# A change to a kernel

A Trainium2 kernel in Tile. Each change is traced through the code before it is run; then its result is given, and at the end why.

## The inputs

The reference program's inputs, by name, type and shape:

~~~text
x: float32 [8, 256, 32, 32]
L0_conv_ln_w: float32 [4, 256]
L0_conv_ln_b: float32 [4, 256]
L0_conv_in_proj_w: float32 [4, 1024, 256]
L0_conv_conv_w: float32 [4, 512, 4]
L0_conv_conv_b: float32 [4, 512]
L0_conv_x_proj_w: float32 [4, 48, 512]
L0_conv_dt_proj_w: float32 [4, 512, 16]
L0_conv_dt_proj_b: float32 [4, 512]
L0_conv_A_log: float32 [4, 512, 16]
L0_conv_D: float32 [4, 512]
L0_conv_out_proj_w: float32 [4, 256, 512]
L0_conv_se_w1: float32 [64, 256]
L0_conv_se_b1: float32 [64]
L0_conv_se_w2: float32 [256, 64]
L0_conv_se_b2: float32 [256]
L0_conv_bn_w: float32 [256]
L0_conv_bn_b: float32 [256]
L1_conv_w_proj: float32 [256, 768]
L1_conv_b_proj: float32 [768]
L1_conv_w_out: float32 [256, 256]
L1_conv_b_out: float32 [256]
L2_conv_Wq: float32 [256, 256]
L2_conv_bq: float32 [256]
L2_conv_Wk: float32 [256, 256]
L2_conv_bk: float32 [256]
L2_conv_Wv: float32 [256, 256]
L2_conv_bv: float32 [256]
L2_conv_gamma: float32 [1]
L3_conv_Wq: float32 [256, 256]
L3_conv_bq: float32 [256]
L3_conv_Wk: float32 [256, 256]
L3_conv_bk: float32 [256]
L3_conv_Wv: float32 [256, 256]
L3_conv_bv: float32 [256]
L3_conv_Wo: float32 [256, 256]
L3_conv_bo: float32 [256]
~~~

## The kernel

This version passes the check below.

~~~python
import math
from contextlib import ExitStack
from itertools import chain
import numpy as np
import concourse.bass as bass
import concourse.tile as tile
from concourse import mybir
from concourse._compat import with_exitstack
from concourse.masks import make_identity
F32 = mybir.dt.float32
AF = mybir.ActivationFunctionType
ALU = mybir.AluOpType
AX = mybir.AxisListType
PSUM = bass.MemoryType.PSUM
DRAM = bass.MemoryType.DRAM
P = 128
B, C, HW = 8, 256, 1024
CT = C // P
T = 512
NCH = HW // T
NL, DI, DS, DTR, K = 4, 512, 16, 16, 4
DT = DI // P
NG = 2
TT = HW // P
H = P // 2
NB = T // P
NGR = DS // NG
X_B, X_C, XP = 32, 96, 112
V_CW, V_CB, V_DB, V_AL, V_D, V_LW, V_LB, V_N = 0, 16, 20, 24, 88, 92, 94, 96
G_SEB2, G_BNW, G_BNB, G_BQ1, G_BK1, G_BO1, G_BQ2, G_BK2, G_BQ3, G_BK3, G_BO3, G_N = range(0, 24, 2)
def mamba_phase(tc, ctx, a, spill, ident, gvec, stats):
    nc = tc.nc
    cst = ctx.enter_context(tc.tile_pool(name="m_cst", bufs=1))
    wp = ctx.enter_context(tc.tile_pool(name="m_w", bufs=1))
    wk1 = ctx.enter_context(tc.tile_pool(name="m_wk1", bufs=1))
    wk2 = ctx.enter_context(tc.tile_pool(name="m_wk2", bufs=2))
    wk5 = ctx.enter_context(tc.tile_pool(name="m_wk5", bufs=5))
    wk3 = ctx.enter_context(tc.tile_pool(name="m_wk3", bufs=3))
    dgp = ctx.enter_context(tc.tile_pool(name="m_dg", bufs=NGR + 3))
    dap = ctx.enter_context(tc.tile_pool(name="m_da", bufs=8))
    drp = ctx.enter_context(tc.tile_pool(name="m_dr", bufs=3, space=DRAM))
    ps_b = ctx.enter_context(tc.tile_pool(name="m_psb", bufs=2, space=PSUM))
    ps_y = ctx.enter_context(tc.tile_pool(name="m_psy", bufs=1, space=PSUM))
    ps_m = ctx.enter_context(tc.tile_pool(name="m_psm", bufs=2, space=PSUM))
    mean_w = cst.tile([P, P], F32, name="mean_w")
    nc.gpsimd.memset(mean_w, 1.0 / C)
    eps = cst.tile([P, 1], F32, name="eps")
    nc.gpsimd.memset(eps, 1e-5)
    twin = cst.tile([P, H], F32, name="twin")
    for r in range(2):
        nc.vector.tensor_copy(twin[r * H:(r + 1) * H, :], ident[r * H:(r + 1) * H, r * H:(r + 1) * H])
    se1 = cst.tile([P, CT, 64], F32, name="se1")
    nc.sync.dma_start(se1, a["se_w1"])
    se2 = cst.tile([64, C], F32, name="se2")
    nc.sync.dma_start(se2, a["se_w2"])
    seb1 = cst.tile([64, 1], F32, name="seb1")
    nc.sync.dma_start(seb1, a["se_b1"])
    def weights(l):
        w = {}
        v = w["vec"] = wp.tile([P, V_N], F32, name=f"vec{l}", tag="vec", bufs=2)
        nc.sync.dma_start(v, a["m_vec"][l])
        w["in"] = wp.tile([P, CT, 2 * DI], F32, name=f"win{l}", tag="win")
        nc.sync.dma_start(w["in"], a["m_in"][l])
        w["x"] = wp.tile([P, DT, XP], F32, name=f"wx{l}", tag="wx")
        nc.sync.dma_start(w["x"], a["m_x"][l])
        w["dt"] = wp.tile([H + DTR, DI], F32, name=f"wdt{l}", tag="wdt")
        for r in range(2):
            nc.sync.dma_start(w["dt"][r * H:r * H + DTR, :], a["m_dt"][l])
        w["A"] = wp.tile([P, DT * DS], F32, name=f"A{l}", tag="A", bufs=2)
        nc.scalar.activation(w["A"], v[:, V_AL:V_AL + DT * DS], AF.Exp)
        nc.vector.tensor_scalar_mul(w["A"], w["A"], -1.0)
        w["cd"] = wp.tile([P, DT * K, H], F32, name=f"cd{l}", tag="cd")
        for j in range(DT * K):
            nc.gpsimd.tensor_scalar_mul(w["cd"][:, j, :], twin, v[:, V_CW + j:V_CW + j + 1])
        w["dd"] = wp.tile([P, DT, H], F32, name=f"dd{l}", tag="dd", bufs=2)
        for j in range(DT):
            nc.gpsimd.tensor_scalar_mul(w["dd"][:, j, :], twin, v[:, V_D + j:V_D + j + 1])
        ps = ps_m.tile([P, T], F32, name=f"pib{l}", tag="mm")
        for e in range(2 * DT):
            for k in range(CT):
                nc.tensor.matmul(ps[:, e:e + 1], lhsT=w["in"][:, k, e * P:(e + 1) * P], rhs=v[:, V_LB + k:V_LB + k + 1],
                                 start=(k == 0), stop=(k == CT - 1))
        w["ib"] = wp.tile([P, 2 * DT], F32, name=f"ib{l}", tag="ib")
        nc.vector.tensor_copy(w["ib"], ps[:, :2 * DT])
        for k in range(CT):
            nc.vector.tensor_scalar_mul(w["in"][:, k, :], w["in"][:, k, :], v[:, V_LW + k:V_LW + k + 1])
        return w
    def out_weights(l, w):
        w["out"] = wp.tile([P, DT, C], F32, name=f"wo{l}", tag="wo")
        nc.sync.dma_start(w["out"], a["m_out"][l])
    def exp_ln_table():
        tc.keep_in_program_order(nc.scalar.preload_act_table_set("natural_log_exp_and_others"))
    def tokens(t):
        return t.rearrange("p (b h t) -> p h b t", h=2, b=NB)
    def halves(t):
        return t.rearrange("p (h b t) -> p h b t", h=2, b=NB)
    def inward(s):
        l, u, b, c, st = s["l"], s["name"], s["b"], s["c"], s["st"]
        w = s["w"] = layers[l]
        x = load_x(s, "x")
        pmu = ps_m.tile([P, T], F32, name=f"pmu{u}", tag="mm")
        for k in range(CT):
            nc.tensor.matmul(pmu, lhsT=mean_w, rhs=x[:, k, :], start=(k == 0), stop=(k == CT - 1))
        xn = wk1.tile([P, CT, T], F32, name=f"xn{u}", tag="xn")
        nc.vector.tensor_tensor(xn, x, pmu.unsqueeze(1).to_broadcast([P, CT, T]), ALU.subtract)
        sq = wk1.tile([P, CT, T], F32, name=f"sq{u}", tag="sq")
        nc.scalar.activation(sq, xn, AF.Square)
        yield
        pvar = ps_m.tile([P, T], F32, name=f"pvar{u}", tag="mm")
        for k in range(CT):
            nc.tensor.matmul(pvar, lhsT=mean_w, rhs=sq[:, k, :], start=(k == 0), stop=(k == CT - 1))
        rstd = sq[:, 0, :]
        nc.scalar.activation(rstd, pvar, AF.Ln, bias=eps)
        nc.scalar.activation(rstd, rstd, AF.Exp, scale=-0.5)
        nc.vector.tensor_tensor(xn, xn, rstd.unsqueeze(1).to_broadcast([P, CT, T]), ALU.mult)
        yield
        def in_proj(e):
            ps = ps_m.tile([P, T], F32, name=f"pin{u}_{e}", tag="mm")
            for k in range(CT):
                nc.tensor.matmul(ps, lhsT=w["in"][:, k, e * P:(e + 1) * P], rhs=xn[:, k, :],
                                 start=(k == 0), stop=(k == CT - 1))
            return ps
        if c == 0:
            st["tail"] = [wk2.tile([P, 2, K - 1], F32, name=f"tail{u}_{q}", tag=f"tail{q}") for q in range(DT // 2)]
        s["xin"] = []
        for q in range(DT // 2):
            xr = wk1.tile([P, 2, K - 1 + T], F32, name=f"xr{u}_{q}", tag="xr")
            if c == 0:
                nc.gpsimd.memset(xr[:, :, 0:K - 1], 0.0)
            else:
                nc.gpsimd.tensor_copy(xr[:, :, 0:K - 1], st["tail"][q])
            for e in range(2):
                j = 2 * q + e
                ps = in_proj(j)
                nc.scalar.activation(xr[:, e, K - 1:], ps, AF.Identity, bias=w["ib"][:, j:j + 1])
                yield
            pcs = [ps_m.tile([P, T], F32, name=f"pc{u}_{q}_{r}", tag="mm") for r in range(2)]
            for k in range(K):
                for r in range(2):
                    for e in range(2):
                        j = 2 * q + e
                        nc.tensor.matmul(pcs[r][e * H:(e + 1) * H, :], lhsT=w["cd"][r * H:(r + 1) * H, j * K + k, :],
                                         rhs=xr[r * H:(r + 1) * H, e, k:k + T], start=(k == 0), stop=(k == K - 1))
            xin = wk5.tile([P, 2, T], F32, name=f"xin{u}_{q}", tag="xin")
            for r in range(2):
                nc.scalar.activation(xin[:, r, :], pcs[r], AF.Identity, bias=w["vec"][:, V_CB + 2 * q + r:V_CB + 2 * q + r + 1])
            s["xin"].append(xin)
            if c == 0:
                nc.gpsimd.tensor_copy(st["tail"][q], xr[:, :, T:T + K - 1])
            yield
        sz = s["sz"] = wk3.tile([P, DT, T], F32, name=f"sz{u}", tag="sz")
        for e in range(DT):
            ps = in_proj(DT + e)
            nc.scalar.activation(sz[:, e, :], ps, AF.Identity, bias=w["ib"][:, DT + e:DT + e + 1])
            if e < DT - 1:
                yield
        for q in range(DT // 2):
            nc.scalar.activation(s["xin"][q], s["xin"][q], AF.Silu)
        nc.scalar.activation(sz, sz, AF.Silu)
        exp_ln_table()
        if s["last"] and l + 1 < NL:
            more_weights(l + 1)
        yield
    def onward(s):
        w, u, xin = s["w"], s["name"], s["xin"]
        def col(i):
            return w["vec"][:, i:i + 1]
        pp = ps_m.tile([P, T], F32, name=f"pp{u}", tag="mm")
        for i in range(DT):
            nc.tensor.matmul(pp[:XP, :], lhsT=w["x"][:, i, :], rhs=xin[i // 2][:, i % 2, :], start=(i == 0), stop=(i == DT - 1))
        proj = wk1.tile([XP, T], F32, name=f"proj{u}", tag="proj")
        nc.scalar.copy(tokens(proj), halves(pp[:XP, :]))
        cd = s["cd"] = drp.tile([DS, T], F32, name=f"cdr{u}", tag="cdr")
        for h in range(2):
            nc.sync.dma_start(halves(cd)[:, h], tokens(proj[X_C:X_C + DS, :])[:, h])
        yield
        pb = ps_m.tile([P, NB, DS], F32, name=f"pb{u}", tag="mm")
        for k in range(NB):
            nc.tensor.transpose(pb[:, k, :], proj[X_B:X_B + DS, k * P:(k + 1) * P], ident[X_B:X_B + DS, X_B:X_B + DS])
        bt = s["bt"] = wk2.tile([P, NB, DS], F32, name=f"bt{u}", tag="bt")
        nc.scalar.copy(bt, pb)
        s["dt"], s["dtxT"], s["dg"] = [], [], []
        for q in range(DT // 2):
            dt = wk3.tile([P, 2, T], F32, name=f"dt{u}_{q}", tag="dt")
            s["dt"].append(dt)
            e = wk1.tile([P, 2, T], F32, name=f"e{u}_{q}", tag="e")
            for r in range(2):
                i = 2 * q + r
                pd = ps_m.tile([P, T], F32, name=f"pd{u}_{i}", tag="mm")
                nc.tensor.matmul(pd, lhsT=w["dt"][r * H:r * H + DTR, i * P:(i + 1) * P], rhs=tokens(proj[r * H:r * H + DTR, :]),
                                 start=True, stop=True)
                nc.scalar.activation(e[:, r, :], pd, AF.Abs, bias=col(V_DB + i))
                nc.scalar.activation(dt[:, r, :], pd, AF.Relu, bias=col(V_DB + i))
            nc.scalar.activation(e, e, AF.Exp, scale=-1.0)
            yield
            one = wk1.tile([P, 2, T], F32, name=f"one{u}_{q}", tag="dtx")
            nc.scalar.activation(one, e, AF.Identity, bias=1.0)
            ln = wk1.tile([P, 2, T], F32, name=f"ln{u}_{q}", tag="sq")
            nc.scalar.activation(ln, one, AF.Ln)
            nc.vector.scalar_tensor_tensor(e, one, 1.0, e, ALU.subtract, ALU.subtract)
            nc.vector.tensor_tensor(dt, dt, e, ALU.subtract)
            nc.vector.tensor_tensor(dt, dt, ln, ALU.add)
            yield
        for q in range(DT // 2):
            dtx = wk1.tile([P, 2, T], F32, name=f"dtx{u}_{q}", tag="dtx")
            for i in range(2):
                nc.gpsimd.tensor_tensor(tokens(dtx[:, i, :]), halves(s["dt"][q][:, i, :]), halves(xin[q][:, i, :]), ALU.mult)
            dtxT = wk3.tile([P, 2, NB, P], F32, name=f"dtxT{u}_{q}", tag="dtxT")
            s["dtxT"].append(dtxT)
            yield
            for i in range(2):
                pt = ps_m.tile([P, NB, P], F32, name=f"pt{u}_{q}_{i}", tag="mm")
                for k in range(NB):
                    nc.tensor.transpose(pt[:, k, :], dtx[:, i, k * P:(k + 1) * P], ident)
                nc.scalar.copy(dtxT[:, i, :, :], pt)
            yield
    def diagonal(s):
        g, bt = len(s["dg"]), s["bt"]
        dg = dgp.tile([P, NB, H, NG], F32, name=f"dg{s['name']}_{g}", tag="dg")
        nc.gpsimd.tensor_tensor(dg, twin.unsqueeze(1).unsqueeze(3).to_broadcast([P, NB, H, NG]),
                                bt[:, :, NG * g:NG * (g + 1)].unsqueeze(2).to_broadcast([P, NB, H, NG]), ALU.mult)
        s["dg"].append(dg)
    def load_x(s, what):
        x = wk2.tile([P, CT, T], F32, name=f"{what}{s['name']}", tag="x")
        b, c = s["b"], s["c"]
        src = a["x"][b].rearrange("(k p) t -> p k t", p=P)[:, :, c * T:(c + 1) * T] if s["l"] == 0 else spill[b][c]
        nc.sync.dma_start(x, src)
        return x
    def outward(s):
        w, u, b, c, st = s["w"], s["name"], s["b"], s["c"], s["st"]
        x = load_x(s, "xo")
        for m in range(CT):
            po = ps_m.tile([P, T], F32, name=f"po{u}_{m}", tag="mm")
            for i in range(DT):
                nc.tensor.matmul(po, lhsT=w["out"][:, i, m * P:(m + 1) * P], rhs=s["sz"][:, i, :],
                                 start=(i == 0), stop=(i == DT - 1))
                if i == 1:
                    yield
            nc.vector.tensor_tensor(x[:, m, :], po, x[:, m, :], ALU.add)
            if m == 0:
                yield
        nc.sync.dma_start(spill[b][c], x)
        if s["l"] < NL - 1:
            return
        if c == 0:
            st["sm"] = wk2.tile([P, NCH, CT], F32, name=f"sm{b}", tag="sm")
        nc.vector.tensor_reduce(st["sm"][:, c, :], x, AX.X, ALU.add)
        yield
        if c < NCH - 1:
            return
        p1 = ps_m.tile([P, T], F32, name=f"se1_{b}", tag="mm")
        for k in range(CT * NCH):
            nc.tensor.matmul(p1[:64, 0:1], lhsT=se1[:, k % CT, :], rhs=st["sm"][:, k // CT, k % CT:k % CT + 1],
                             start=(k == 0), stop=(k == CT * NCH - 1))
        g1 = wk2.tile([64, 1], F32, name=f"g1_{b}", tag="g1")
        nc.scalar.activation(g1, p1[:64, 0:1], AF.Relu, scale=1.0 / HW, bias=seb1)
        yield
        p2 = ps_m.tile([P, T], F32, name=f"se2_{b}", tag="mm")
        for m in range(CT):
            nc.tensor.matmul(p2[:, m:m + 1], lhsT=se2[:, m * P:(m + 1) * P], rhs=g1, start=True, stop=True)
        g2 = wk2.tile([P, CT], F32, name=f"g2_{b}", tag="g2")
        nc.vector.tensor_tensor(g2, p2[:, :CT], gvec[:, G_SEB2:G_SEB2 + CT], ALU.add)
        nc.scalar.activation(g2, g2, AF.Sigmoid)
        exp_ln_table()
        yield
        for h in range(NCH):
            y = x if h == c else wk1.tile([P, CT, T], F32, name=f"sx{b}_{h}", tag="dtx")
            if h != c:
                nc.sync.dma_start(y, spill[b][h])
            r = wk1.tile([P, CT, T], F32, name=f"res{b}_{h}", tag="e")
            nc.sync.dma_start(r, a["x"][b].rearrange("(k p) t -> p k t", p=P)[:, :, h * T:(h + 1) * T])
            for m in range(CT):
                nc.vector.scalar_tensor_tensor(y[:, m, :], y[:, m, :], g2[:, m:m + 1], r[:, m, :], ALU.mult, ALU.add)
                nc.vector.bn_stats(stats[:, m, (b * NCH + h) * 6:(b * NCH + h + 1) * 6], y[:, m, :])
            nc.sync.dma_start(spill[b][h], y)
            yield
    def forced(s, q, g, i):
        bx = ps_b.tile([P, T, NG], F32, name=f"bx{s['name']}_{q}_{g}_{i}", tag="bx")
        for k in range(NB):
            for h in range(2):
                for r in range(2):
                    t = h * (T // 2) + k * H
                    nc.tensor.matmul(bx[r * H:(r + 1) * H, t:t + H, :], lhsT=s["dtxT"][q][h * H:(h + 1) * H, i, k, r * H:(r + 1) * H],
                                     rhs=s["dg"][g][h * H:(h + 1) * H, k, :, :], start=True, stop=True)
        return bx
    def decays(s, q, g):
        das = []
        for i in range(2):
            for j in range(NG):
                da = dap.tile([P, T], F32, name=f"da{s['name']}_{q}_{g}_{i}_{j}", tag="da")
                nn = (2 * q + i) * DS + NG * g + j
                nc.scalar.activation(da, s["dt"][q][:, i, :], AF.Exp, scale=s["w"]["A"][:, nn:nn + 1])
                das.append(da)
        return das
    def summed(s, q, g, j, h):
        if g == 0 and j == 0:
            s["y"] = [ps_y.tile([P, T], F32, name=f"y{s['name']}_{q}_{r}", tag=f"y{r}") for r in range(2)]
            for r in range(2):
                for i in range(2):
                    nc.tensor.matmul(s["y"][r][i * H:(i + 1) * H, :], lhsT=s["w"]["dd"][r * H:(r + 1) * H, 2 * q + i, :],
                                     rhs=s["xin"][q][r * H:(r + 1) * H, i, :], start=True, stop=False)
        for r in range(2):
            for i in range(2):
                nc.tensor.matmul(s["y"][r][i * H:(i + 1) * H, :], lhsT=twin[r * H:(r + 1) * H, :], rhs=h[r * H:(r + 1) * H, i, j, :],
                                 start=False, stop=(g == NGR - 1 and j == NG - 1))
    def gate(s, q):
        for r in range(2):
            z = s["sz"][:, 2 * q + r, :]
            nc.vector.tensor_tensor(z, s["y"][r], z, ALU.mult)
    units = []
    for l in range(NL):
        for b in range(B):
            st = {}
            for c in range(NCH):
                units.append({"l": l, "b": b, "c": c, "st": st, "name": f"{l}_{b}_{c}", "last": (b, c) == (B - 1, NCH - 1)})
    steps = [(s, q, g) for s in units for q in range(DT // 2) for g in range(NGR)]
    per_unit = len(steps) // len(units)
    das, cts, hs = {}, {}, {}
    def ahead(i):
        if i >= len(steps):
            return
        s, q, g = steps[i]
        ct = cts[i] = wk3.tile([P, NG, T], F32, name=f"ct{s['name']}_{q}_{g}", tag="ct")
        nc.sync.dma_start(ct, s["cd"][NG * g:NG * (g + 1), :].partition_broadcast(P))
        das[i] = decays(s, q, g)
    def state(i, k, bx):
        s, q, g = steps[i]
        if k == 0:
            hs[i] = wk3.tile([P, 2, NG, T], F32, name=f"h{s['name']}_{q}_{g}", tag="h")
        c, st = s["c"], s["st"]
        if c == 0 and "h" not in st:
            st["h"] = wk2.tile([P, DT // 2, NGR, 2, NG], F32, name=f"hc{s['name']}", tag="hc")
        for j in range(NG):
            init = 0.0 if c == 0 else st["h"][:, q, g, k, j:j + 1]
            nc.vector.tensor_tensor_scan(hs[i][:, k, j, :], das[i][2 * k + j], bx[:, :, j], init, ALU.mult, ALU.add)
    def product(i):
        s, q, g = steps[i]
        h = hs[i]
        if s["c"] < NCH - 1:
            nc.scalar.copy(s["st"]["h"][:, q, g, :, :], h[:, :, :, T - 1])
        nc.gpsimd.tensor_tensor(h, h, cts.pop(i).unsqueeze(1).to_broadcast([P, 2, NG, T]), ALU.mult)
        del das[i]
    layers = []
    def more_weights(l):
        layers.append(weights(l))
    def run(what):
        for _ in what:
            pass
    more_weights(0)
    run(inward(units[0]))
    run(onward(units[0]))
    for _ in range(NGR):
        diagonal(units[0])
    run(inward(units[1]))
    out_weights(0, layers[0])
    LAG, AHEAD = 2, 2
    for i in range(AHEAD):
        ahead(i)
    AT = ((inward, 2, (0, 1, 2, 3, 5, 6, 8, 9, 11, 12, 13, 14)), (onward, 1, (1, 3, 5, 7, 8, 9, 10, 11, 12)),
          (outward, -1, (3, 4, 6, 7, 9, 10, 11, 12, 13)))
    DIAGONALS = (4, 5, 6, 10, 11, 12, 13, 14)
    side = {}
    for i in range(len(steps) + LAG):
        n, at = divmod(i, per_unit)
        if i < len(steps):
            ahead(i + AHEAD)
            bxs = [forced(*steps[i], k) for k in range(2)]
            for k in range(2):
                state(i, k, bxs[k])
            product(i)
        if i >= LAG:
            s, q, g = steps[i - LAG]
            for j in range(NG):
                summed(s, q, g, j, hs[i - LAG])
            del hs[i - LAG]
            if g == NGR - 1:
                gate(s, q)
        if n == len(units):
            continue
        for what, d, when in AT:
            if not 0 <= n + d < len(units) or at not in when:
                continue
            if at == when[0]:
                side[what] = what(units[n + d])
            next(side[what], None)
            if at == when[-1]:
                run(side.pop(what))
                if what == outward and "out" not in units[n]["w"]:
                    out_weights(units[n]["l"], units[n]["w"])
        if at in DIAGONALS and n + 1 < len(units):
            diagonal(units[n + 1])
    run(outward(units[-1]))
ATT_W = ("wq1", "wk1", "wv1", "wo1", "wq2", "wk2", "wv2", "wq3", "wk3", "wv3", "wo3")
def bn_scale(nc, cst, gvec, stats):
    eps = cst.tile([P, 1], F32, name="eps2")
    nc.gpsimd.memset(eps, 1e-5)
    mv = cst.tile([P, CT, 2], F32, name="mv")
    bsc = cst.tile([P, CT], F32, name="bsc")
    for m in range(CT):
        nc.vector.bn_aggr(mv[:, m, :], stats[:, m, :])
    nc.scalar.activation(bsc, mv[:, :, 1], AF.Ln, bias=eps)
    nc.scalar.activation(bsc, bsc, AF.Exp, scale=-0.5)
    nc.vector.tensor_tensor(bsc, bsc, gvec[:, G_BNW:G_BNW + CT], ALU.mult)
    return mv, bsc
LAG = {1: 3, 2: 2}
BESIDE = {(0, 1): 13, (1, 3): 49, (1, 1): 50, (3, 3): 16, (3, 0): 4}
def attention_phase(tc, ctx, a, spill, ident, gvec, stats, out, top):
    nc = tc.nc
    cst = ctx.enter_context(tc.tile_pool(name="f_cst", bufs=1))
    xp = ctx.enter_context(tc.tile_pool(name="f_x", bufs=4))
    qp = ctx.enter_context(tc.tile_pool(name="f_q", bufs=3))
    kp = ctx.enter_context(tc.tile_pool(name="f_k", bufs=2))
    pp = ctx.enter_context(tc.tile_pool(name="f_p", bufs=6))
    zp = ctx.enter_context(tc.tile_pool(name="f_z", bufs=3))
    l2 = ctx.enter_context(tc.tile_pool(name="f_l2", bufs=2))
    sp = ctx.enter_context(tc.tile_pool(name="f_s", bufs=2))
    ps_s = ctx.enter_context(tc.tile_pool(name="f_pss", bufs=2, space=PSUM))
    ps_o = ctx.enter_context(tc.tile_pool(name="f_pso", bufs=4, space=PSUM))
    def load(name, shape, src):
        t = cst.tile(shape, F32, name=name)
        nc.sync.dma_start(t, src)
        return t
    w = {k: load(k, [P, CT, C], a[k]) for k in ATT_W if k not in ("wq2", "wk2")}
    pe = load("pe", [P, CT, HW], a["pe"])
    bv = {n: load(f"bv{n}", [P, C], a[f"bv{n}"].partition_broadcast(P)) for n in (1, 2, 3)}
    gamma = load("gamma", [P, 1], a["gamma"].partition_broadcast(P))
    ones = cst.tile([P, 64], F32, name="ones")
    nc.gpsimd.memset(ones, 1.0)
    ok = cst.tile([P, T], F32, name="ok")
    nc.gpsimd.memset(ok, 1.0)
    mv, bsc = bn_scale(nc, cst, gvec, stats)
    def gcol(i):
        return gvec[:, i:i + 1]
    rows = [load(k, [P, CT, C], a[k]) for k in ("wq2_rows", "wk2_rows")]
    w["wq2"] = cst.tile([P, CT, C], F32, name="wqk2")
    bias2 = cst.tile([P, CT], F32, name="bias2")
    for m in range(CT):
        ps = ps_o.tile([P, T], F32, name=f"wqk2_{m}", tag="o")
        for k in range(CT):
            nc.tensor.matmul(ps[:, :C], lhsT=rows[0][:, k, m * P:(m + 1) * P], rhs=rows[1][:, k, :],
                             start=(k == 0), stop=(k == CT - 1))
        nc.vector.tensor_copy(w["wq2"][:, m, :], ps[:, :C])
        ps = ps_o.tile([P, T], F32, name=f"bias2_{m}", tag="o")
        for k in range(CT):
            nc.tensor.matmul(ps[:, :1], lhsT=rows[1][:, k, m * P:(m + 1) * P], rhs=gcol(G_BQ2 + k),
                             start=(k == 0), stop=(k == CT - 1))
        nc.vector.tensor_copy(bias2[:, m:m + 1], ps[:, :1])
    def project(name, wt, m, x, half):
        ps = ps_o.tile([P, T], F32, name=name, tag="o")
        for k in range(CT):
            nc.tensor.matmul(ps, lhsT=wt[:, k, m * P:(m + 1) * P], rhs=x[:, k, half * T:(half + 1) * T],
                             start=(k == 0), stop=(k == CT - 1))
        return ps
    def qkv(n, b, x, bq, bk, s):
        u = f"{n}_{b}"
        q = s["q"] = qp.tile([P, CT, HW], F32, name=f"fq{u}", tag="q")
        k = s["k"] = kp.tile([P, CT, HW], F32, name=f"fk{u}", tag="k") if bk is not None else None
        v = s["v"] = qp.tile([P, TT, C], F32, name=f"fv{u}", tag="v")
        for m in range(CT):
            for dst, wn, bias in ((q, "wq", bq), (k, "wk", bk)):
                if dst is None:
                    continue
                for half in range(2):
                    ps = project(f"f{wn}{u}_{m}_{half}", w[f"{wn}{n}"], m, x, half)
                    nc.vector.tensor_scalar(dst[:, m, half * T:(half + 1) * T], ps, bias[:, m:m + 1], None, ALU.add)
                    yield
        for t in range(0, TT, 2):
            ps = ps_o.tile([P, 2, C], F32, name=f"fwv{u}_{t}", tag="o")
            for j in range(2):
                for kc in range(CT):
                    nc.tensor.matmul(ps[:, j, :], lhsT=x[:, kc, (t + j) * P:(t + j + 1) * P], rhs=w[f"wv{n}"][:, kc, :],
                                     start=(kc == 0), stop=(kc == CT - 1))
            nc.vector.tensor_tensor(v[:, t:t + 2, :], ps, bv[n].unsqueeze(1).to_broadcast([P, 2, C]), ALU.add)
            yield
    def heads(n, b, s, D, scale):
        u = f"{n}_{b}"
        q, k, v = s["q"], s["k"], s["v"]
        pairs = P // D // 2
        steps = [(m, half, kt) for m in range(CT) for half in range(2) for kt in range(TT)]
        probs, acc = {}, {}
        def weights(i):
            m, half, kt = steps[i]
            scs = [ps_s.tile([P, 2, T], F32, name=f"fs{u}_{i}_{j}", tag="s") for j in range(pairs)]
            for h in range(2 * pairs):
                r = h * D
                nc.tensor.matmul(scs[h // 2][:, h % 2, :], lhsT=k[r:r + D, m, kt * P:(kt + 1) * P], rhs=q[r:r + D, m, half * T:(half + 1) * T],
                                 start=True, stop=True)
            ps = probs[i] = []
            for j in range(pairs):
                p = pp.tile([P, 2, T], F32, name=f"fp{u}_{i}_{j}", tag="p")
                nc.scalar.activation(p, scs[j], AF.Exp, scale=scale)
                ps.append(p)
        def product(i):
            m, half, kt = steps[i]
            if kt == 0:
                acc["o"] = ps_o.tile([P, T], F32, name=f"fo{u}_{m}_{half}", tag="o")
                acc["z"] = [zp.tile([P, 2, T], F32, name=f"fz{u}_{m}_{half}_{j}", tag="z") for j in range(pairs)]
            ps = probs[i]
            for h in range(2 * pairs):
                r = h * D
                nc.tensor.matmul(acc["o"][r:r + D, :], lhsT=v[:, kt, m * P + r:m * P + r + D], rhs=ps[h // 2][:, h % 2, :],
                                 start=(kt == 0), stop=(kt == TT - 1))
            if kt:
                for j in range(pairs):
                    add = nc.gpsimd.tensor_tensor if j else nc.vector.tensor_tensor
                    add(acc["z"][j], acc["z"][j] if kt > 1 else probs[i - 1][j], ps[j], ALU.add)
                del probs[i - 1]
        def divide(i):
            m, half, kt = steps[i]
            if kt < TT - 1:
                return
            del probs[i]
            z = ps_o.tile([P, T], F32, name=f"fzs{u}_{m}_{half}", tag="o")
            for h in range(2 * pairs):
                r = h * D
                nc.tensor.matmul(z[r:r + D, :], lhsT=ones[:, :D], rhs=acc["z"][h // 2][:, h % 2, :], start=True, stop=True)
            rec = sp.tile([P, T], F32, name=f"frec{u}_{m}_{half}", tag="rec")
            nc.vector.reciprocal(rec, z)
            nc.vector.tensor_tensor(q[:, m, half * T:(half + 1) * T], acc["o"], rec, ALU.mult)
            for op, bound in ((ALU.is_le, 1e25), (ALU.is_ge, 1e-37)):
                f = sp.tile([P, T], F32, name=f"fok{u}_{m}_{half}_{bound}", tag="f")
                nc.gpsimd.tensor_scalar(f, rec, bound, None, op)
                nc.gpsimd.tensor_tensor(ok, ok, f, ALU.mult)
        lag = LAG[pairs]
        for i in range(len(steps) + lag + 1):
            if i < len(steps):
                weights(i)
            if 0 <= i - lag - 1:
                divide(i - lag - 1)
            if lag <= i < len(steps) + lag:
                product(i - lag)
            yield
    def residual(b, x, s):
        for m in range(CT):
            for half in range(2):
                sl = slice(half * T, (half + 1) * T)
                ps = project(f"fpo1_{b}_{m}_{half}", w["wo1"], m, s["q"], half)
                nc.vector.scalar_tensor_tensor(x[:, m, sl], ps, gcol(G_BO1 + m), x[:, m, sl], ALU.add, ALU.add)
                yield
    def output(b, s):
        for m in range(CT):
            for half in range(2):
                sl = slice(half * T, (half + 1) * T)
                ps = project(f"fpo3_{b}_{m}_{half}", w["wo3"], m, s["q"], half)
                y = sp.tile([P, T], F32, name=f"fy3_{b}_{m}_{half}", tag="y")
                nc.vector.tensor_scalar(y, ps, gcol(G_BO3 + m), None, ALU.add)
                nc.sync.dma_start(out[b, m * P:(m + 1) * P, sl], y)
                yield
    def layer2(b, x):
        s = {}
        yield from qkv(2, b, x, bias2, None, s)
        q, v = s["q"], s["v"]
        for t in range(TT):
            u = f"{b}_{t}"
            sc = ps_s.tile([P, 2, T], F32, name=f"fs2{u}", tag="s")
            for half in range(2):
                for m in range(CT):
                    nc.tensor.matmul(sc[:, half, :], lhsT=q[:, m, t * P:(t + 1) * P], rhs=x[:, m, half * T:(half + 1) * T],
                                     start=(m == 0), stop=(m == CT - 1))
            e = l2.tile([P, 1], F32, name=f"fe2{u}", tag="e")
            nc.vector.tensor_reduce(e, sc, AX.XY, ALU.min)
            p = l2.tile([P, HW], F32, name=f"fp2{u}", tag="p2")
            z = l2.tile([P, 1], F32, name=f"fz2{u}", tag="z")
            nc.scalar.activation(p, sc.rearrange("p h t -> p (h t)"), AF.Exp, bias=e, scale=-1.0, accum_out=z)
            yield
            rz = l2.tile([P, 1], F32, name=f"frz2{u}", tag="rz")
            nc.vector.reciprocal(rz, z)
            dg = l2.tile([P, P], F32, name=f"fdg2{u}", tag="dg")
            nc.vector.tensor_scalar(dg, ident, rz, gamma, ALU.mult, ALU.mult)
            pt = l2.tile([P, TT, P], F32, name=f"fpt2{u}", tag="pt")
            for g in range(2):
                ps = ps_o.tile([P, TT // 2, P], F32, name=f"ft2{u}_{g}", tag="o")
                for j in range(TT // 2):
                    kt = g * TT // 2 + j
                    nc.tensor.matmul(ps[:, j, :], lhsT=p[:, kt * P:(kt + 1) * P], rhs=dg, start=True, stop=True)
                nc.vector.tensor_copy(pt[:, g * TT // 2:(g + 1) * TT // 2, :], ps)
            yield
            po = ps_o.tile([P, CT, P], F32, name=f"fo2{u}", tag="o")
            for m in range(CT):
                for kt in range(TT):
                    nc.tensor.matmul(po[:, m, :], lhsT=v[:, kt, m * P:(m + 1) * P], rhs=pt[:, kt, :],
                                     start=(kt == 0), stop=(kt == TT - 1))
            nc.vector.tensor_tensor(s["q"][:, :, t * P:(t + 1) * P], po, x[:, :, t * P:(t + 1) * P], ALU.add)
            yield
        nc.gpsimd.tensor_tensor(x, s["q"], pe, ALU.add)
        yield
    xs = {}
    def begin(b, s):
        x = xs[b] = xp.tile([P, CT, HW], F32, name=f"fx{b}", tag="x")
        for h in range(NCH):
            nc.sync.dma_start(x[:, :, h * T:(h + 1) * T], spill[b][h])
        for m in range(CT):
            nc.vector.tensor_scalar(x[:, m, :], x[:, m, :], mv[:, m, 0:1], bsc[:, m:m + 1], ALU.subtract, ALU.mult)
            nc.vector.tensor_scalar(x[:, m, :], x[:, m, :], gcol(G_BNB + m), None, ALU.add)
        yield
        yield from qkv(1, b, x, gvec[:, G_BQ1:G_BQ1 + CT], gvec[:, G_BK1:G_BK1 + CT], s)
    order = [(1, 0)]
    for b in range(B):
        order += [(1, b + 1)] if b + 1 < B else []
        order += [(3, b)]
    state = {o: {} for o in order}
    def beside(i):
        if i:
            n, b = order[i - 1]
            if n == 1:
                yield from residual(b, xs[b], state[1, b])
                yield from layer2(b, xs[b])
            else:
                yield from output(b, state[3, b])
        if i + 1 < len(order):
            n, b = order[i + 1]
            if n == 1:
                yield from begin(b, state[1, b])
            else:
                yield from qkv(3, b, xs[b], gvec[:, G_BQ3:G_BQ3 + CT], gvec[:, G_BK3:G_BK3 + CT], state[3, b])
    for _ in begin(0, state[1, 0]):
        pass
    for i, (n, b) in enumerate(order):
        side = beside(i)
        D = 64 if n == 1 else 32
        count = CT * 2 * TT
        work = BESIDE[(order[i - 1][0] if i else 0, order[i + 1][0] if i + 1 < len(order) else 0)]
        done = 0
        for g, _ in enumerate(heads(n, b, state[n, b], D, D ** -0.5)):
            while done * count < work * (g + 1):
                next(side, None)
                done += 1
        for _ in side:
            pass
    for _ in output(B - 1, state[3, B - 1]):
        pass
    low = cst.tile([P, 1], F32, name="low")
    nc.vector.tensor_reduce(low, ok, AX.X, ALU.min)
    ps = ps_o.tile([P, T], F32, name="fcount", tag="o")
    nc.tensor.matmul(ps[0:1, 0:1], lhsT=low, rhs=ones[:, 0:1], start=True, stop=True)
    nc.vector.tensor_scalar(top, ps[0:1, 0:1], P - 0.5, None, ALU.is_lt)
def general_attention(tc, ctx, a, spill, ident, gvec, stats, out):
    nc = tc.nc
    xp = ctx.enter_context(tc.tile_pool(name="a_x", bufs=2))
    cst = ctx.enter_context(tc.tile_pool(name="a_cst", bufs=1))
    qp = ctx.enter_context(tc.tile_pool(name="a_q", bufs=1))
    pp = ctx.enter_context(tc.tile_pool(name="a_p", bufs=3))
    tp = ctx.enter_context(tc.tile_pool(name="a_t", bufs=2))
    sp = ctx.enter_context(tc.tile_pool(name="a_s", bufs=2))
    ps_s = ctx.enter_context(tc.tile_pool(name="a_pss", bufs=2, space=PSUM))
    ps_t = ctx.enter_context(tc.tile_pool(name="a_pst", bufs=2, space=PSUM))
    ps_o = ctx.enter_context(tc.tile_pool(name="a_pso", bufs=2, space=PSUM))
    def load(name, shape, src):
        t = cst.tile(shape, F32, name=name)
        nc.sync.dma_start(t, src)
        return t
    w = {k: load("g_" + k, [P, CT, C], a[k]) for k in ATT_W}
    pe = load("g_pe", [P, CT, HW], a["pe"])
    bv = {n: load(f"g_bv{n}", [P, C], a[f"bv{n}"].partition_broadcast(P)) for n in (1, 2, 3)}
    gamma = load("g_gamma", [P, 1], a["gamma"].partition_broadcast(P))
    ones = cst.tile([P, P], F32, name="g_ones")
    nc.gpsimd.memset(ones, 1.0)
    mv, bsc = bn_scale(nc, cst, gvec, stats)
    def gcol(i):
        return gvec[:, i:i + 1]
    def project(name, wt, m, x, half):
        ps = ps_o.tile([P, T], F32, name=name, tag="o")
        for k in range(CT):
            nc.tensor.matmul(ps, lhsT=wt[:, k, m * P:(m + 1) * P], rhs=x[:, k, half * T:(half + 1) * T],
                             start=(k == 0), stop=(k == CT - 1))
        return ps
    def attention(n, b, x, gq, gk, heads, scale, op, finish):
        u = f"{n}_{b}"
        D = C // heads
        q = qp.tile([P, CT, HW], F32, name=f"q{u}", tag="q")
        k = qp.tile([P, CT, HW], F32, name=f"k{u}", tag="k")
        for m in range(CT):
            for half in range(2):
                sl = slice(half * T, (half + 1) * T)
                ps = project(f"pq{u}_{m}_{half}", w[f"wq{n}"], m, x, half)
                nc.vector.tensor_scalar(q[:, m, sl], ps, gcol(gq + m), scale, ALU.add, ALU.mult)
                ps = project(f"pk{u}_{m}_{half}", w[f"wk{n}"], m, x, half)
                nc.scalar.activation(k[:, m, sl], ps, AF.Identity, bias=gcol(gk + m))
        va = qp.tile([P, TT, heads, 2 * D if 2 * D <= P else D], F32, name=f"va{u}", tag="va")
        if 2 * D <= P:
            nc.gpsimd.memset(va[:, :, :, D:], 1.0)
        for t in range(TT):
            ps = ps_o.tile([P, T], F32, name=f"pv{u}_{t}", tag="o")
            for kc in range(CT):
                nc.tensor.matmul(ps[:, :C], lhsT=x[:, kc, t * P:(t + 1) * P], rhs=w[f"wv{n}"][:, kc, :],
                                 start=(kc == 0), stop=(kc == CT - 1))
            nc.vector.tensor_tensor(va[:, t, :, :D], ps[:, :C].rearrange("p (h d) -> p h d", h=heads),
                                    bv[n].rearrange("p (h d) -> p h d", h=heads), ALU.add)
        def operands(h):
            if D > P:
                return [(q[:, m, :], k[:, m, :]) for m in range(CT)]
            r = h * D % P
            return [(q[r:r + D, h * D // P, :], k[r:r + D, h * D // P, :])]
        def weights(h, t):
            s = ps_s.tile([P, HW], F32, name=f"s{u}_{h}_{t}", tag="s")
            qk = operands(h)
            for half in range(2):
                for j, (qj, kj) in enumerate(qk):
                    nc.tensor.matmul(s[:, half * T:(half + 1) * T], lhsT=qj[:, t * P:(t + 1) * P],
                                     rhs=kj[:, half * T:(half + 1) * T], start=(j == 0), stop=(j == len(qk) - 1))
            e = sp.tile([P, 1], F32, name=f"e{u}_{h}_{t}", tag="e", bufs=4)
            nc.vector.tensor_reduce(e, s, AX.X, op, negate=(op == ALU.max))
            p = pp.tile([P, HW], F32, name=f"p{u}_{h}_{t}", tag="p")
            nc.scalar.activation(p, s, AF.Exp, bias=e, scale=1.0 if op == ALU.max else -1.0)
            return p
        def turn(h, t, p, pt):
            for g in range(2):
                ps = ps_t.tile([P, TT // 2, P], F32, name=f"t{u}_{h}_{t}_{g}", tag="t")
                for j in range(TT // 2):
                    kt = g * TT // 2 + j
                    nc.tensor.transpose(ps[:, j, :], p[:, kt * P:(kt + 1) * P], ident)
                qc = t % (TT // 2) * P
                copy = nc.scalar.copy if g else nc.vector.tensor_copy
                copy(pt[:, g * TT // 2:(g + 1) * TT // 2, qc:qc + P], ps)
        def product(h, half, pt):
            def accumulate(name, rows, lhsT):
                o = ps_o.tile([P, T], F32, name=name, tag="o")
                for kt in range(TT):
                    nc.tensor.matmul(o[:rows, :], lhsT=lhsT(kt), rhs=pt[:, kt, :], start=(kt == 0), stop=(kt == TT - 1))
                return o
            name = f"o{u}_{h}_{half}"
            if 2 * D <= P:
                o = accumulate(name, 2 * D, lambda kt: va[:, kt, h, :])
                finish(h, half, [o[:D, :]], o[D:2 * D, :])
            else:
                sums = accumulate(name, P, lambda kt: ones)
                finish(h, half, [accumulate(f"{name}_{m}", P, lambda kt: va[:, kt, 0, m * P:(m + 1) * P]) for m in range(CT)], sums)
        steps = [(h, t) for h in range(heads) for t in range(TT)]
        ps_, pts = {}, {}
        for i in range(len(steps) + 2):
            if i < len(steps):
                ps_[i] = weights(*steps[i])
            if 0 <= i - 1 < len(steps):
                h, t = steps[i - 1]
                half = t // (TT // 2)
                if t % (TT // 2) == 0:
                    pts[h, half] = tp.tile([P, TT, T], F32, name=f"pt{u}_{h}_{half}", tag="pt")
                turn(h, t, ps_.pop(i - 1), pts[h, half])
            if i >= 2:
                h, t = steps[i - 2]
                half = t // (TT // 2)
                if t % (TT // 2) == TT // 2 - 1:
                    product(h, half, pts.pop((h, half)))
    def normalized(n, b, heads, res):
        D = C // heads
        def finish(h, half, os, sums):
            sl = slice(half * T, (half + 1) * T)
            rec = sp.tile([D, T], F32, name=f"rec{n}_{b}_{h}_{half}", tag="rec")
            nc.vector.reciprocal(rec, sums)
            r = h * D % P
            nc.vector.tensor_tensor(res[r:r + D, h * D // P, sl], os[0], rec, ALU.mult)
        return finish
    def layer1(b, x):
        res = qp.tile([P, CT, HW], F32, name=f"res1_{b}", tag="res")
        attention(1, b, x, G_BQ1, G_BK1, 4, 64 ** -0.5, ALU.max, normalized(1, b, 4, res))
        for m in range(CT):
            for half in range(2):
                sl = slice(half * T, (half + 1) * T)
                ps = project(f"po1_{b}_{m}_{half}", w["wo1"], m, res, half)
                nc.vector.scalar_tensor_tensor(x[:, m, sl], ps, gcol(G_BO1 + m), x[:, m, sl], ALU.add, ALU.add)
    def layer2(b, x):
        def finish(h, half, os, sums):
            sl = slice(half * T, (half + 1) * T)
            rec = sp.tile([P, T], F32, name=f"rec2_{b}_{half}", tag="rec")
            nc.vector.reciprocal(rec, sums)
            for m in range(CT):
                t = sp.tile([P, T], F32, name=f"t2_{b}_{half}_{m}", tag="t")
                nc.vector.tensor_tensor(t, os[m], rec, ALU.mult)
                nc.vector.scalar_tensor_tensor(x[:, m, sl], t, gamma, x[:, m, sl], ALU.mult, ALU.add)
        attention(2, b, x, G_BQ2, G_BK2, 1, 1.0, ALU.min, finish)
    def layer3(b, x):
        nc.gpsimd.tensor_tensor(x, x, pe, ALU.add)
        res = qp.tile([P, CT, HW], F32, name=f"res3_{b}", tag="res")
        attention(3, b, x, G_BQ3, G_BK3, 8, 32 ** -0.5, ALU.max, normalized(3, b, 8, res))
        for m in range(CT):
            for half in range(2):
                sl = slice(half * T, (half + 1) * T)
                ps = project(f"po3_{b}_{m}_{half}", w["wo3"], m, res, half)
                y = sp.tile([P, T], F32, name=f"y3_{b}_{m}_{half}", tag="t")
                nc.scalar.activation(y, ps, AF.Identity, bias=gcol(G_BO3 + m))
                nc.sync.dma_start(out[b, m * P:(m + 1) * P, sl], y)
    for b in range(B):
        x = xp.tile([P, CT, HW], F32, name=f"gx{b}", tag="x")
        for h in range(NCH):
            nc.sync.dma_start(x[:, :, h * T:(h + 1) * T], spill[b][h])
        for m in range(CT):
            nc.vector.tensor_scalar(x[:, m, :], x[:, m, :], mv[:, m, 0:1], bsc[:, m:m + 1], ALU.subtract, ALU.mult)
            nc.vector.tensor_scalar(x[:, m, :], x[:, m, :], gcol(G_BNB + m), None, ALU.add)
        layer1(b, x)
        layer2(b, x)
        layer3(b, x)
@with_exitstack
def tile_kernel(ctx: ExitStack, tc: tile.TileContext, a, out):
    nc = tc.nc
    top = ctx.enter_context(tc.tile_pool(name="top", bufs=1))
    ident = top.tile([P, P], F32, name="ident")
    make_identity(nc, ident)
    gvec = top.tile([P, G_N], F32, name="gvec")
    nc.sync.dma_start(gvec, a["g_vec"])
    stats = top.tile([P, CT, B * NCH * 6], F32, name="stats")
    flag = top.tile([1, 1], mybir.dt.int32, name="flag")
    dr = ctx.enter_context(tc.tile_pool(name="spill", bufs=1, space=DRAM))
    spill = [[dr.tile([P, CT, T], F32, name=f"spill{b}_{c}") for c in range(NCH)] for b in range(B)]
    with ExitStack() as phase:
        mamba_phase(tc, phase, a, spill, ident, gvec, stats)
    with ExitStack() as phase:
        attention_phase(tc, phase, a, spill, ident, gvec, stats, out, flag)
    again = nc.values_load(flag[0:1, 0:1], min_val=0, max_val=1, skip_runtime_bounds_check_because="it is written by a comparison")
    with tc.If(again > 0):
        with ExitStack() as phase:
            general_attention(tc, phase, a, spill, ident, gvec, stats, out)
def position_encoding():
    c, h, w = C, 32, 32
    d = c // 2
    div = np.exp(np.arange(0.0, d, 2, dtype=np.float32) * np.float32(-(math.log(10000.0) / d)))
    pw = np.arange(w, dtype=np.float32)[:, None] * div
    ph = np.arange(h, dtype=np.float32)[:, None] * div
    pe = np.zeros((c, h, w), np.float32)
    pe[0:d:2] = np.sin(pw).T[:, None, :]
    pe[1:d:2] = np.cos(pw).T[:, None, :]
    pe[d::2] = np.sin(ph).T[:, :, None]
    pe[d + 1::2] = np.cos(ph).T[:, :, None]
    return pe.reshape(CT, P, HW).transpose(1, 0, 2)
def layout(i):
    i = {k: np.asarray(v) for k, v in i.items()}
    m = {k[8:]: v for k, v in i.items() if k.startswith("L0_conv_")}
    def lhs(w):
        *lead, o, n = w.shape
        w = w.reshape(*lead, o, n // P, P)
        return np.moveaxis(w, (-1, -2, -3), (-3, -2, -1))
    def vec(v):
        return np.moveaxis(v.reshape(*v.shape[:-1], -1, P), -1, -2)
    def tiles(w):
        L, n, k = w.shape
        return w.reshape(L, n // P, P, k).transpose(0, 2, 1, 3).reshape(L, P, -1)
    swap = np.arange(DI).reshape(DT // 2, 2, 2, H).transpose(0, 2, 1, 3).reshape(DI)
    m["conv_w"] = m["conv_w"][:, swap]
    m["in_proj_w"] = np.concatenate([m["in_proj_w"][:, swap], m["in_proj_w"][:, DI + swap]], axis=1)
    m["out_proj_w"] = m["out_proj_w"][:, :, swap]
    xw = np.zeros((NL, XP, DI), np.float32)
    for at, n in ((0, 0), (X_B, DTR), (H, 0), (X_C, DTR + DS)):
        xw[:, at:at + 16] = m["x_proj_w"][:, n:n + 16]
    wp1 = i["L1_conv_w_proj"].reshape(C, 4, 3, 64).transpose(2, 0, 1, 3).reshape(3, CT, P, C).transpose(0, 2, 1, 3)
    bp1 = i["L1_conv_b_proj"].reshape(4, 3, 64).transpose(1, 0, 2).reshape(3, C)
    return {
        "x": i["x"].reshape(B, C, HW),
        "m_vec": np.concatenate(
            [tiles(m["conv_w"]), vec(m["conv_b"]), vec(m["dt_proj_b"]), tiles(m["A_log"]), vec(m["D"]), vec(m["ln_w"]), vec(m["ln_b"])], axis=2
        ),
        "m_in": lhs(m["in_proj_w"]),
        "m_x": lhs(xw),
        "m_dt": m["dt_proj_w"].transpose(0, 2, 1),
        "m_out": lhs(m["out_proj_w"]),
        "se_w1": lhs(m["se_w1"]),
        "se_b1": m["se_b1"][:, None],
        "se_w2": m["se_w2"].T,
        "g_vec": np.concatenate(
            [vec(v) for v in (m["se_b2"], m["bn_w"], m["bn_b"], bp1[0], bp1[1], i["L1_conv_b_out"], i["L2_conv_bq"], i["L2_conv_bk"],
                              i["L3_conv_bq"], i["L3_conv_bk"], i["L3_conv_bo"])], axis=1
        ),
        "wq1": wp1[0],
        "wk1": wp1[1],
        "wv1": wp1[2],
        "bv1": bp1[2].reshape(1, C),
        "wo1": i["L1_conv_w_out"].reshape(CT, P, C).transpose(1, 0, 2),
        **{f"w{x}2": lhs(i[f"L2_conv_W{x}"]) for x in "qkv"},
        "bv2": i["L2_conv_bv"].reshape(1, C),
        **{f"w{x}2_rows": i[f"L2_conv_W{x}"].reshape(CT, P, C).transpose(1, 0, 2) for x in "qk"},
        "gamma": i["L2_conv_gamma"].reshape(1, 1),
        **{f"w{x}3": lhs(i[f"L3_conv_W{x}"]) for x in "qkvo"},
        "bv3": i["L3_conv_bv"].reshape(1, C),
        "pe": position_encoding(),
    }
def kernel(**inputs):
    import concourse.bacc as bacc
    from concourse.bass_utils import run_bass_kernel_spmd
    nc = bacc.Bacc("TRN2", target_bir_lowering=False, num_devices=1)
    arrays = {f"in_{k}": np.ascontiguousarray(v) for k, v in layout(inputs).items()}
    a = {k[3:]: nc.dram_tensor(k, v.shape, F32, kind="ExternalInput").ap() for k, v in arrays.items()}
    out = nc.dram_tensor("out", (B, C, HW), F32, kind="ExternalOutput").ap()
    with tile.TileContext(nc) as tc:
        tile_kernel(tc, a, out)
    r = run_bass_kernel_spmd(nc, [arrays], core_ids=[0])
    return r.results[0]["out"].reshape(B, C, 32, 32)
~~~

## The check

Each version is built for the chip and then run in the instruction-level simulator with its race detector on. The run must end, and the outputs must be finite and agree with the reference within bounds. A version can fail by a data race, a semaphore race, a deadlock, NaN or inf, wrong values, a read of memory that it has not written, or a refusal by the build. The simulator fills memory that was never written with NaN and refuses most reads of bytes that still belong to an earlier tile. Tile gives a tile its slot at its first write; tiles of one tag take their slots in the order in which the code first writes them, while other ready work may be reordered; a deadlock over slots is found when the kernel is built.

## Change 1, to the kernel above

~~~diff
--- before.py
+++ after.py
@@ -28,8 +28,20 @@
 X_B, X_C, XP = 32, 96, 112
 V_CW, V_CB, V_DB, V_AL, V_D, V_LW, V_LB, V_N = 0, 16, 20, 24, 88, 92, 94, 96
 G_SEB2, G_BNW, G_BNB, G_BQ1, G_BK1, G_BO1, G_BQ2, G_BK2, G_BQ3, G_BK3, G_BO3, G_N = range(0, 24, 2)
+class InOrder:
+    def __init__(self, tc, engine):
+        self.tc, self.engine = tc, engine
+    def __getattr__(self, name):
+        def call(*args, **kwargs):
+            return self.tc.keep_in_program_order(getattr(self.engine, name)(*args, **kwargs))
+        return call
+class Engines:
+    def __init__(self, tc):
+        nc = tc.nc
+        self.tensor, self.vector, self.scalar, self.gpsimd = (InOrder(tc, e) for e in (nc.tensor, nc.vector, nc.scalar, nc.gpsimd))
+        self.sync = nc.sync
 def mamba_phase(tc, ctx, a, spill, ident, gvec, stats):
-    nc = tc.nc
+    nc = Engines(tc)
     cst = ctx.enter_context(tc.tile_pool(name="m_cst", bufs=1))
     wp = ctx.enter_context(tc.tile_pool(name="m_w", bufs=1))
     wk1 = ctx.enter_context(tc.tile_pool(name="m_wk1", bufs=1))
@@ -89,7 +101,7 @@
         w["out"] = wp.tile([P, DT, C], F32, name=f"wo{l}", tag="wo")
         nc.sync.dma_start(w["out"], a["m_out"][l])
     def exp_ln_table():
-        tc.keep_in_program_order(nc.scalar.preload_act_table_set("natural_log_exp_and_others"))
+        nc.scalar.preload_act_table_set("natural_log_exp_and_others")
     def tokens(t):
         return t.rearrange("p (b h t) -> p h b t", h=2, b=NB)
     def halves(t):
@@ -109,10 +121,9 @@
         pvar = ps_m.tile([P, T], F32, name=f"pvar{u}", tag="mm")
         for k in range(CT):
             nc.tensor.matmul(pvar, lhsT=mean_w, rhs=sq[:, k, :], start=(k == 0), stop=(k == CT - 1))
-        rstd = sq[:, 0, :]
-        nc.scalar.activation(rstd, pvar, AF.Ln, bias=eps)
-        nc.scalar.activation(rstd, rstd, AF.Exp, scale=-0.5)
-        nc.vector.tensor_tensor(xn, xn, rstd.unsqueeze(1).to_broadcast([P, CT, T]), ALU.mult)
+        nc.scalar.activation(pvar, pvar, AF.Ln, bias=eps)
+        nc.scalar.activation(pvar, pvar, AF.Exp, scale=-0.5)
+        nc.vector.tensor_tensor(xn, xn, pvar.unsqueeze(1).to_broadcast([P, CT, T]), ALU.mult)
         yield
         def in_proj(e):
             ps = ps_m.tile([P, T], F32, name=f"pin{u}_{e}", tag="mm")
@@ -264,7 +275,7 @@
         exp_ln_table()
         yield
         for h in range(NCH):
-            y = x if h == c else wk1.tile([P, CT, T], F32, name=f"sx{b}_{h}", tag="dtx")
+            y = x if h == c else wk2.tile([P, CT, T], F32, name=f"sx{b}_{h}", tag="x")
             if h != c:
                 nc.sync.dma_start(y, spill[b][h])
             r = wk1.tile([P, CT, T], F32, name=f"res{b}_{h}", tag="e")
~~~

### Trace

1. The diff, hunk by hunk.
   - New classes `InOrder` and `Engines`: inside `mamba_phase`, every tensor, vector, scalar and gpsimd instruction passes through `tc.keep_in_program_order`. `sync` stays bare.
   - `exp_ln_table` drops its own call, since the wrapper makes it.
   - `inward`: Ln and Exp run in place on `pvar` (PSUM, tag "mm", one 2 KiB bank), no longer in `sq[:, 0, :]`. The multiply reads `pvar`.
   - `outward`: `sx` moves from `wk1` tag "dtx" (1 slot) to `wk2` tag "x" (2 slots). Its shape [P,2,512] matches that tag.

2. The wrapper. `__getattr__` fires only for missing names, so `tc` and `engine` resolve normally. `mamba_phase` uses only tensor, vector, scalar, gpsimd and sync of `nc`, and all five exist. No caller uses a return value. The preload's result was already accepted by the same method, and it is still wrapped exactly once. The method's body is not printed; its use for a table load on ScalarE shows an order on the instruction's own engine.

3. Main question: with each engine's order fixed, does any first write need a slot whose release lies behind it on the same chain? One unit has 16 positions `at`. The segments fall as follows.
   - `inward` (unit n+2): x/xn/sq @0; pvar @1; xr q0 @2,3; conv @5; xr q1 @6,8; conv @9; sz @11-14.
   - `onward` (n+1): proj @1; dt/e q0 @3, rest @5; q1 @7, rest @8; dtx q0 @9, transposes @10; dtx q1 @11, transposes @12.
   - `outward` (n-1): po0 @3,4; po1 @6,7; se1 @9; se2 @10; h=0 @11; h=1 @12; end @13.

4. One-slot tags. `xn` lives 0 to 14. `sq` lives 0 to 1, and `ln` in the same tag is written and finished at 5 and again at 8. `xr` lives 2-5 and 6-9, and `proj` 1-7. Tag "e": `e` lives 3-5 and 7-8, while `res` is used only at 11 and 12. Tag "dtx": `one` at 5 and 8, `dtx` 9-10 and 11-12. No lifetimes overlap in program order.

5. The old `sx` in "dtx" would have been dangerous here. At 11 it follows dtx q1, whose transposes come at 12 behind `forced`. Those need bx slots from scans that stand behind the `sx` arithmetic on VectorE. That cycle is gone now that `sx` uses "x".

6. Tag "x", 2 slots. The inward x is written and last read at 0 (`pmu`, `xn`). `xo` lives from 3 to 7, or to 12 in layer 3 with c=1. `sx` at 11 takes the second slot and finishes there, and the next inward x comes at 0 of the next unit. At most two are live. In the last `run(outward(units[-1]))` there are only `xo` and `sx`. `sx` is filled by `nc.sync.dma_start(y, spill[b][h])` from a tile stored by the c=0 outward, before its first read.

7. Tag "mm", 2 slots. `po0` is held over the yield 3 to 4 with nothing between. `po1` is held from 6 to 7, where onward's two `pd` tiles run first. They share the other slot, because pd0 is finished by its Abs and Relu before pd1's matmul. The pair `pcs` is needed at 5 and 9, when no po is held. `pvar` is born and dies inside @1.

8. Multi-slot tags.
   - `xin`, 5: at 9 live are n's q1 (read by `summed` at 10), two of n+1 and two of n+2, exactly 5.
   - `dt`, 3: at 3 live are n's q0 and q1 and the new q0, 3. n's q0 ends with `ahead` at 5, so at 7 the count is again 3.
   - `dtxT`: 3 at 12.
   - `sz`: n-1's last read is at 7 and the new write at 11, 3 live.
   - `dg`, 11: 8+3 after 6; at 10, dg[0..2] of unit n are done and the next can be written.
   - `h`: i-2, i-1, i make 3.
   - `ct`: i, i+1, i+2 make 3, `ct` i-1 having ended in `product(i-1)`.
   - `y0`, `y1`: gated one iteration before the next `summed` at g=0.

9. `da` has 8 slots and 4 tiles a step. At iteration i, `ahead(i + AHEAD)` writes das[i+2] on ScalarE while das[i] and das[i+1] fill all 8. The readers of das[i] are the scans in `state(i)`, later in the program. Is that a cycle? The scans are on VectorE and need das[i] (written two iterations back), bx of step i, and carries written earlier. `forced(i)` on PE needs dtxT, dg and bx slots freed by scans i-1. None of these needs a ScalarE instruction at or after das[i+2]. First trip: das[0], das[1] are written, das[2] waits on scan 0, and scan 0 waits on nothing of das[2]. A middle trip has the same shape. ScalarE stalls but moves on. Nothing printed shows an order across engines that would close a cycle.

10. Layer change. `more_weights(l+1)` runs at the end of the last unit's inward (@14). `win`, `cd` and `ib` have had their last reads by then, so the in-order pib matmuls and cd multiplies can proceed. `vec`, `A` and `dd` have two slots. `wx` and `wdt` are still wanted by `onward` of the last unit, one unit later; only DMAs write them, and no compute instruction of `weights` touches them. Those DMAs stay unpinned, so other ready loads such as `ct` may go ahead. `wo` is reloaded after the old layer's last outward ends at 13.

11. In-place PSUM. The Trainium skill's PSUM page lets ScalarE read PSUM and write it with 4-byte dtypes, which covers F32. VectorE may take one PSUM tensor input: `xn` is in SBUF and only `pvar` is in PSUM, as with `pmu`. ACT writes do not change the written bits, but the next "mm" matmul groups begin with start=True. All accesses go through one tile, so Tile orders matmul, Ln, Exp and multiply, bank conflicts included. The values are the same fp32 numbers. `sq` now keeps its data, which nobody else reads.

12. ScalarE tables. Silu and Sigmoid are followed by the preload, kept in order as before. Space: no tag grows.

13. Weighing. No certain fault was found. The riskiest point is `da` under fixed order, closed by the scans in `state` depending only on earlier ScalarE work. Next is `sx`, closed by inward's x ending at position 0. The remaining doubt is the unprinted semantics of `keep_in_program_order` and the blocked `wx` load. The forecast is a pass.

Verdict before the run: it passes the check (chance of passing: 82 in 100).

### Result

The version passed the check. It also gave the right result on a Trainium2 chip.

## Why change 1 passed

A near version deadlocked:

~~~text
DeadlockException: Deadlock detected!
Tile xo3_1_0_60579 (needed by I-60580, InstDMACopy from kernel.py::238) is waiting for a slot of tag 'x' of pool 'm_wk2' (bufs=2); all of that tag's slots are held by x3_2_1_60344, xo3_0_1_59376.
Tile res0_1_60084 (needed by I-60085, InstDMACopy from kernel.py::282) is waiting for a slot of tag 'e' of pool 'm_wk1' (bufs=1); all of that tag's slots are held by res0_0_60000.
Tile sx0_0_59998 (needed by I-59999, InstDMACopy from kernel.py::280) is waiting for a slot of tag 'dtx' of pool 'm_wk1' (bufs=1); all of that tag's slots are held by dtx3_1_1_1_59994.
[cut]
~~~

From that version to this one:

~~~diff
--- before.py
+++ after.py
@@ -276,5 +276,5 @@
         yield
         for h in range(NCH):
-            y = x if h == c else wk1.tile([P, CT, T], F32, name=f"sx{b}_{h}", tag="dtx")
+            y = x if h == c else wk2.tile([P, CT, T], F32, name=f"sx{b}_{h}", tag="x")
             if h != c:
                 nc.sync.dma_start(y, spill[b][h])
~~~

The likeliest place to break is `sx` once every compute engine's order is fixed. This version puts it in tag "x": at position 11 only `xo` is also live there, since the last inward `x` was consumed at position 0. The line `wk2.tile(..., tag="x")` keeps it free of pending work.

The near version used "dtx". Its message says `sx0_0` waits for the only slot, held by `dtx3_1_1_1`, the q=1 tile written just before it at position 11 and transposed at 12. The rest of the cycle is likely, read from the code:
- The second transpose tile needs an "mm" slot. One slot holds `pt` for i=0, the other inward's `pin` of position 12.
- The ScalarE copy out of `pin` stands behind the decays of step 14.
- Those need "da" slots that only the scans of step 12 free (8 slots, 4 tiles a step).
- Those scans stand on VectorE behind the arithmetic on `sx`.

The waiting `res0_1` and `xo3_1_0` are loads stuck behind the same stall. The deciding rule, from the code and the message: under fixed engine order, a slot's release must not depend on work queued behind its next user.

The trace in hindsight. Step 6 decided it, with step 4 for the other single-slot tags. Step 5 named the right danger by a wrong path: `forced` needs "bx slots from scans that stand behind the `sx` arithmetic". Step 12's two bx tiles reuse the slots of step 11, whose scans are issued before position 11's side work. The scans behind `sx` are those of step 12, and they free "da" slots for step 14.

Step 9 counted "da" correctly but left out the side work queued on VectorE before the scans, which is where the near version's cycle passes. The pass settles the doubts in steps 10 and 13 about the `wx` load and the unprinted `keep_in_program_order`, for this version only. The slot counts in step 8 hold when recounted.

To carry over. When a change fixes each engine's program order, check for every tile that reuses a slot that the old tile's last readers need nothing queued behind the new tile's users, following "mm" and "da" style slot waits through the other engines.
